# Reordering of the hand-over from the token lists to the lone blocks and first routed slots, with finer load semaphores

A Trainium2 kernel in raw Bass, reviewed for correctness before it was run.

## The reference

~~~python
import numpy as np
import jax
import jax.numpy as jnp
def _softmax(x, axis=-1):
    return jax.nn.softmax(x, axis=axis)
def _gelu(x):
    return jax.nn.gelu(x, approximate=True)
def _silu(x):
    return jax.nn.silu(x)
def _sigmoid(x):
    return jax.nn.sigmoid(x)
def _layernorm(x, axis=-1, eps=1e-05):
    m = jnp.mean(x, axis=axis, keepdims=True)
    v = jnp.var(x, axis=axis, keepdims=True)
    return (x - m) / jnp.sqrt(v + eps)
def _scatter_add(tgt, idx, src, axis=0):
    return tgt.at[idx].add(src)
def _segment_sum(src, seg, n):
    return jax.ops.segment_sum(src, seg, n)
kernel_name = 'mk_seq_preln_d1_jaxref_r4_bfeaa9'
def setup_inputs(seed: int=0):
    np.random.seed(seed)
    _w = jnp.asarray
    def _L0_attn_setup():
        import jax, jax.numpy as jnp
        import numpy as np
        from jax import lax
        DIM = 256
        B, N = (4, 1024)
        def _rmsnorm(x, gamma):
            scale = jnp.asarray(x.shape[-1], x.dtype) ** 0.5
            norm = jnp.sqrt(jnp.sum(x * x, axis=-1, keepdims=True))
            return x / jnp.maximum(norm, 1e-12) * scale * gamma
        key = jax.random.key(seed)
        k1, k2 = jax.random.split(key)
        x = jax.random.normal(k1, (B, N, DIM), dtype=jnp.float32)
        w_qkva = jax.random.normal(k2, (3 * DIM, DIM), dtype=jnp.float32) * DIM ** (-0.5)
        gamma = jnp.ones((DIM,), dtype=jnp.float32)
        return {'x': x, 'w_qkva': w_qkva, 'gamma': gamma}
    _L0_attn_in = _L0_attn_setup()
    def _L0_ffn_setup():
        import jax, jax.numpy as jnp
        import numpy as np
        D_MODEL = 256
        HIDDEN = 1024
        NUM_ROUTED = 7
        TOP_K = 2
        def _swiglu(x_flat, wg, wu, wd):
            g = jnp.einsum('nd,edh->enh', x_flat, wg)
            u = jnp.einsum('nd,edh->enh', x_flat, wu)
            h = jax.nn.silu(g) * u
            return jnp.einsum('enh,ehd->end', h, wd)
        key = jax.random.key(seed)
        ks = jax.random.split(key, 8)
        s = 0.02
        return {'x': jax.random.normal(ks[0], (4, 512, D_MODEL), jnp.float32), 'router_w': jax.random.normal(ks[1], (NUM_ROUTED, D_MODEL), jnp.float32) * s, 'w_gate': jax.random.normal(ks[2], (NUM_ROUTED, D_MODEL, HIDDEN), jnp.float32) * s, 'w_up': jax.random.normal(ks[3], (NUM_ROUTED, D_MODEL, HIDDEN), jnp.float32) * s, 'w_down': jax.random.normal(ks[4], (NUM_ROUTED, HIDDEN, D_MODEL), jnp.float32) * s, 'sw_gate': jax.random.normal(ks[5], (1, D_MODEL, HIDDEN), jnp.float32) * s, 'sw_up': jax.random.normal(ks[6], (1, D_MODEL, HIDDEN), jnp.float32) * s, 'sw_down': jax.random.normal(ks[7], (1, HIDDEN, D_MODEL), jnp.float32) * s}
    _L0_ffn_in = _L0_ffn_setup()
    _d = {'L0_attn_x': _L0_attn_in['x'], 'L0_attn_w_qkva': _L0_attn_in['w_qkva'], 'L0_attn_gamma': _L0_attn_in['gamma'], 'L0_ffn_router_w': _L0_ffn_in['router_w'], 'L0_ffn_w_gate': _L0_ffn_in['w_gate'], 'L0_ffn_w_up': _L0_ffn_in['w_up'], 'L0_ffn_w_down': _L0_ffn_in['w_down'], 'L0_ffn_sw_gate': _L0_ffn_in['sw_gate'], 'L0_ffn_sw_up': _L0_ffn_in['sw_up'], 'L0_ffn_sw_down': _L0_ffn_in['sw_down']}
    _x0 = _d['L0_attn_x']
    _d['L0_attn_x'] = jax.random.normal(jax.random.fold_in(jax.random.key(seed), 1), (4, 1024, 256), dtype=_x0.dtype)
    del _x0
    return _d
def reference(L0_attn_x, L0_attn_w_qkva, L0_attn_gamma, L0_ffn_router_w, L0_ffn_w_gate, L0_ffn_w_up, L0_ffn_w_down, L0_ffn_sw_gate, L0_ffn_sw_up, L0_ffn_sw_down):
    def _L0_attn_ref(x, w_qkva, gamma):
        import jax, jax.numpy as jnp
        import numpy as np
        from jax import lax
        DIM = 256
        B, N = (4, 1024)
        def _rmsnorm(x, gamma):
            scale = jnp.asarray(x.shape[-1], x.dtype) ** 0.5
            norm = jnp.sqrt(jnp.sum(x * x, axis=-1, keepdims=True))
            return x / jnp.maximum(norm, 1e-12) * scale * gamma
        h = _rmsnorm(x, gamma)
        qkva = jnp.einsum('bnd,ed->bne', h, w_qkva)
        q, kv, a = jnp.split(qkva, 3, axis=-1)
        a = jax.nn.sigmoid(a)
        def binary_operator(e_i, e_j):
            a_i, kv_i = e_i
            a_j, kv_j = e_j
            return (a_j * a_i, a_j * kv_i + kv_j)
        _, y = lax.associative_scan(binary_operator, (a, kv), axis=1)
        return q * y
    def _L0_ffn_ref(x, router_w, w_gate, w_up, w_down, sw_gate, sw_up, sw_down):
        import jax, jax.numpy as jnp
        import numpy as np
        D_MODEL = 256
        HIDDEN = 1024
        NUM_ROUTED = 7
        TOP_K = 2
        def _swiglu(x_flat, wg, wu, wd):
            g = jnp.einsum('nd,edh->enh', x_flat, wg)
            u = jnp.einsum('nd,edh->enh', x_flat, wu)
            h = jax.nn.silu(g) * u
            return jnp.einsum('enh,ehd->end', h, wd)
        orig_shape = x.shape
        x_flat = x.reshape(-1, orig_shape[-1])
        N = x_flat.shape[0]
        logits = x_flat @ router_w.T
        top_vals, top_idx = jax.lax.top_k(logits, TOP_K)
        top_w = jax.nn.softmax(top_vals, axis=-1)
        combine = jnp.sum(jax.nn.one_hot(top_idx, NUM_ROUTED, dtype=x.dtype) * top_w[..., None], axis=1)
        routed_out = _swiglu(x_flat, w_gate, w_up, w_down)
        mixed = jnp.einsum('end,ne->nd', routed_out, combine)
        shared_out = _swiglu(x_flat, sw_gate, sw_up, sw_down)
        mixed = mixed + jnp.mean(shared_out, axis=0)
        return mixed.reshape(orig_shape)
    x = L0_attn_x
    x = x + _L0_attn_ref(_layernorm(x, axis=-1), L0_attn_w_qkva, L0_attn_gamma)
    x = x + _L0_ffn_ref(_layernorm(x, axis=-1), L0_ffn_router_w, L0_ffn_w_gate, L0_ffn_w_up, L0_ffn_w_down, L0_ffn_sw_gate, L0_ffn_sw_up, L0_ffn_sw_down)
    return x
_drawn_inputs = setup_inputs
def setup_inputs(seed=0):
    import zlib
    import numpy as np
    out = dict(_drawn_inputs(seed))
    spreads = {'L0_attn_gamma': (1.0, 0.2)}
    factors = {'L0_ffn_router_w': 4.691,
     'L0_ffn_w_gate': 3.991,
     'L0_ffn_w_up': 3.944,
     'L0_ffn_w_down': 3.948,
     'L0_ffn_sw_gate': 2.85,
     'L0_ffn_sw_up': 2.817,
     'L0_ffn_sw_down': 2.818}
    for name, (base, spread) in spreads.items():
        noise = np.random.default_rng([zlib.crc32(name.encode()), seed]).standard_normal(out[name].shape)
        drawn = base * np.exp(spread * noise) if base else spread * noise
        out[name] = jnp.asarray(drawn.astype(out[name].dtype))
    for name, factor in factors.items():
        out[name] = (out[name] * factor).astype(out[name].dtype)
    return out
~~~

## The kernel before

This version passed the check below.

Parts that the change does not touch are left out, as marked.

~~~python
from contextlib import ExitStack
import concourse.bass as bass
from concourse import mybir
F32 = mybir.dt.float32
F32R = mybir.dt.float32r
I32 = mybir.dt.int32
ALU = mybir.AluOpType
ACT = mybir.ActivationFunctionType
AX_X = mybir.AxisListType.X
P = 128
SLOT = 256
EPS = 1e-5
TINY2 = 1e-24
LOWEST = -3.0e38
def preln_scan_moe_kernel(nc, x, w_qkva, gamma, router_w, w_gate, w_up, w_down,
                          sw_gate, sw_up, sw_down, out):
    B, S, D = x.shape
    E, _, H = w_gate.shape
    N = B * S
    TILES = N // P
    CH = 512
    CT = CH // P
    NC = N // CH
    KD = D // P
    JH = H // P
    EP = 8
    TOP = 2
    ST = SLOT // P
    SHARED = N // SLOT
    SBN = 6
    SA = SHARED - SBN
    BLOCKS = (TOP * N + E * (P - 1)) // P
    NS = E - 1
    ROUTED = (BLOCKS - NS + 1) // 2
    FULL = ROUTED * SLOT
    THR = N // P
    COLS = NS + ROUTED * ST
    FIRST_LONE = 9
    LATE = 12
    R0 = SA + NS
    LONES = [n for n in range(FIRST_LONE, R0) if n != LATE]
    assert len(LONES) == NS and R0 % 2 == 0
    assert NS % 2 == 0 and ROUTED % 2 == 0 and COLS >= BLOCKS and (BLOCKS - E) // 2 < ROUTED
    GT = 8
    CHUNKS = TOP * TILES // GT
    PAIRS = JH // 2
    WPART = KD * H
# ... lines 48 to 50 left out
    z_dram = nc.dram_tensor("z_rows", [N, D], F32).ap()
    sorted_dram = nc.dram_tensor("sorted_rows", [COLS * P, D], F32).ap()
    y_dram = nc.dram_tensor("expert_rows", [TOP * N + COLS * P, D], F32).ap()
    BK = 32
    NBK = P // BK
    LD = 16 * NBK
# ... lines 57 to 62 left out
    with ExitStack() as ctx:
# ... lines 64 to 157 left out
        DESC, SLOTS = iota_f[:, 0:EP], iota_f[0:1, EP:EP + ROUTED]
# ... lines 159 to 172 left out
        pos_i = sb("pos_i", [P, TILES], I32)
        idx_x = sb("idx_x", [P, COLS], I32)
        idx_y = sb("idx_y", [P, COLS], I32)
        owner_f = sb("owner_f", [1, NS + ROUTED])
        owner = sb("owner", [1, NS + ROUTED], I32)
        assert base[0] <= nc.sbuf_usable_end, base[0]
        ps = ctx.enter_context(nc.psum_tensor("ps", [P, 8, 512], F32))
        def sem(name):
            return ctx.enter_context(nc.semaphore(name))
        x_in = [sem(f"x_in{g}") for g in range(NC)]
        x_half = [sem("x_half0"), sem("x_half1")]
        w_in = [sem(f"w_in{part}") for part in range(3)]
        h_first = sem("h_first")
        hT_first_hi, hT_first_lo = sem("hT_first_hi"), sem("hT_first_lo")
        wT_scaled = sem("wT_scaled")
        small_in = sem("small_in")
        raw_in = [sem(f"raw_in{k}") for k in range(3)]
        lone_in = [sem(f"lone_in{i}") for i in range(NS)]
        first_in = sem("first_in")
        consts = sem("consts")
        pool_step = sem("pool_step")
        dve_step = sem("dve_step")
        prep = sem("prep")
        prep_done = sem("prep_done")
        wT_rounded = sem("wT_rounded")
        wT_split = sem("wT_split")
        mv1_taken = sem("mv1_taken")
        mv1_ready, mv2_ready = sem("mv1_ready"), sem("mv2_ready")
# ... lines 201 to 221 left out
        hot_used = sem("hot_used")
        listed = sem("listed")
        hot = sem("hot")
        pre_psum = sem("pre_psum")
        gap_ready = sem("gap_ready")
        mix_ready = sem("mix_ready")
        routed = sem("routed")
        y_free = sem("y_free")
        gath = [sem("gath0"), sem("gath1")]
# ... lines 231 to 235 left out
        whi_ready = [sem(f"whi_ready{k}") for k in range(3)]
        wlo_ready = [sem(f"wlo_ready{k}") for k in range(3)]
        gu_psum = sem("gu_psum")
        silu_ready = sem("silu_ready")
# ... lines 240 to 250 left out
        PARTS = (2, 1, 0)
        PART_BANKS = (0, 1, 6)
        WARM = (14, 4)
# ... lines 254 to 260 left out
        def col_of(i):
            return i if i < NS else NS + (i - NS) * ST
        def signals(i):
            return 16 * sum(blocks_of(k) for k in range(i % 2, i + 1, 2))
        LISTED = 3 + CHUNKS // 2
        assert LISTED == FIRST_LONE - 2
        OTHERS = 4
        GR = ST + OTHERS
        MIXES = TOP * GR
        T0 = SA * ST
        assert (SBN - 1) * OTHERS == T0
        def h32_of(par, early):
            return h32_early[:, par, :, :] if early else ps[:, 7, :].rearrange("p (j n) -> p j n", j=2)
        block = ctx.enter_context(nc.Block())
        def raw_rows(gate, up, down):
            return (gate.rearrange("(p k) h -> p k h", p=P), up.rearrange("(p k) h -> p k h", p=P),
                    down.rearrange("(j p) d -> p j d", p=P))
        raw_v = [raw[:, 0, :].rearrange("p (k h) -> p k h", k=KD),
                 raw[:, 1, :].rearrange("p (k h) -> p k h", k=KD),
                 raw[:, 2, :].rearrange("p (j d) -> p j d", j=JH)]
        def parts_of(w):
            return [w[:, 0, :].rearrange("p (k h) -> p k h", k=KD),
                    w[:, 1, :].rearrange("p (k h) -> p k h", k=KD),
                    w[:, 2, :].rearrange("p (j d) -> p j d", j=JH)]
        @block.sync
        def _(sp):
# ... lines 287 to 307 left out
            for g in range(NC - 1):
# ... lines 309 to 317 left out
                if g == 0:
                    for u in range(2):
                        load_x(u, u, z_dram, u)
            def load_w(sources, m):
                for k in (1, 0, 2):
                    sp.wait_ge(wlo_ready[k], m)
                    sp.dma_start(raw_v[k], sources[k]).then_inc(raw_in[k], 16)
            def rows_of_expert(i):
                e = sp.value_load(owner[0:1, bass.ds(i, 1)], min_val=0, max_val=E - 1)
                def of(w):
                    return w[bass.ds(e, 1)].rearrange("a r c -> (a r) c")
                return raw_rows(of(w_gate), of(w_up), of(w_down))
            def load_expert(r, m):
                load_w(rows_of_expert(r + NS), m)
            def load_all(i, dst, signal):
                sources = rows_of_expert(i)
                for k in (1, 0, 2):
                    sp.dma_start(parts_of(dst)[k], sources[k]).then_inc(signal, 16)
            def put_x(i):
                sp.wait_ge(gath[i % 2], signals(i))
                if i < NS:
                    sp.dma_start(sorted_dram[i * P:(i + 1) * P], x_stage[:, i % 2, 0, :]).then_inc(x_put[i % 2], 16)
                else:
                    sp.dma_start(rows_of(sorted_dram, i - NS + NS // ST), x_stage[:, i % 2, :, :]
                                 ).then_inc(x_put[i % 2], 16)
            def load_sorted(i):
                n = slot_of(i)
                sp.wait_ge(xT_psum, n + 1)
                sp.wait_ge(x_put[i % 2], 16 * (i // 2 + 1))
                for a in range(NBK):
                    if i < NS:
                        sp.dma_start(x_rows[a * BK:(a + 1) * BK, n % 2, 0:P // BK, :], piece_of(sorted_dram, i, P, a)
                                     ).then_inc(x_ld[n % 2], 16)
                    else:
                        sp.dma_start(x_rows[a * BK:(a + 1) * BK, n % 2, :, :],
                                     piece_of(sorted_dram, i - NS + NS // ST, SLOT, a)).then_inc(x_ld[n % 2], 16)
            def load_lone(i):
                if i >= 3:
                    sp.wait_ge(down_psum, slot_of(i - 3) + 2)
                load_all(i, w_lone[i], lone_in[i])
            def put_pair(r, par, nth):
                sp.wait_ge(gath[par], nth)
                sp.dma_start(rows_of(sorted_dram, r + NS // ST), x_stage[:, par, :, :]).then_inc(x_put[par], 16)
            def load_pair(r, par, nth):
                sp.wait_ge(x_put[par], nth)
                for a in range(NBK):
                    sp.dma_start(x_rows[a * BK:(a + 1) * BK, par, :, :],
                                 piece_of(sorted_dram, r + NS // ST, SLOT, a)).then_inc(x_ld[par], 16)
            store_z(NC - 1)
            sp.wait_ge(z_out[NC - 1], 16)
            for u in range(2):
                load_x(2 + u, 2 + u, z_dram, u)
            for n in range(4, FIRST_LONE):
                load_x(n, n, z_dram, n % 2)
            sp.wait_ge(routed, 1)
            for k in range(3):
                sp.wait_ge(wlo_ready[k], 1)
            load_lone(0)
            sp.wait_ge(listed, 1)
            for i in range(2):
                put_x(i)
                load_sorted(i)
            load_lone(1)
            put_x(2)
            load_sorted(2)
            load_lone(2)
            load_x(LATE, SA - 1, z_dram, LATE % 2)
            for i in range(3, NS):
                load_lone(i)
                put_x(i)
                load_sorted(i)
            sp.wait_ge(down_psum, LATE + 2)
            load_all(NS, w_first, first_in)
            put_x(NS)
            load_sorted(NS)
            sp.wait_ge(down_psum, slot_of(3) + 2)
            load_expert(1, 1)
            put_x(NS + 1)
            P0 = 16 * (NS // 2)
            with sp.Fori(0, ROUTED // 2 - 1) as i:
                load_pair(i * 2 + 1, 1, i * 16 + (P0 + 16))
                put_pair(i * 2 + 2, 0, i * (16 * ST) + (P0 + 32 * ST))
                load_expert(i * 2 + 2, i * 2 + 3)
                load_pair(i * 2 + 2, 0, i * 16 + (P0 + 32))
                put_pair(i * 2 + 3, 1, i * (16 * ST) + (P0 + 32 * ST))
                load_expert(i * 2 + 3, i * 2 + 4)
            load_pair(ROUTED - 1, 1, P0 + 8 * ROUTED)
# ... lines 405 to 424 left out
            for u in range(2):
                sp.wait_ge(y_out[u], signals(NS + ROUTED - 2 + u))
            for u in range(2):
                load_got(u, u)
# ... lines 429 to 436 left out
        def _(pool):
# ... lines 438 to 484 left out
            def split_lo(k, m, buf, source=raw):
                pool.wait_ge(whi_ready[k], m + 1)
                pool.tensor_tensor(w_lo[buf][:, k, :], source[:, k, :], w_hi[buf][:, k, :].bitcast(F32),
                                   ALU.subtract).then_inc(wlo_ready[k], 1)
            pool.wait_ge(pool_step, made[0])
            for g in range(3):
# ... lines 491 to 495 left out
                    scales1(g + 3)
                if 4 <= g < 7:
                    split_lo(g - 4, 0, 0)
            scales2(NC - 1)
            for g in range(NC):
                pool.wait_ge(z_out[g], 16)
            pool.wait_ge(zT_psum, 1)
            pool.memset(hot_val[:, :, :, :, :].bitcast(F32), 0.0).then_inc(hot_clear, 1)
            def gather_x(i):
                if i >= NS:
                    pool.wait_ge(xT_psum, slot_of(i) + 1)
                if i >= 2:
                    pool.wait_ge(x_put[i % 2], 16 * (i // 2))
                for t in range(blocks_of(i)):
                    c = col_of(i) + t
                    pool.indirect_dma_start(
                        x_stage[:, i % 2, t, :], None, z_dram,
                        bass.IndirectOffsetOnAxis(ap=idx_x[:, c:c + 1], axis=0),
                        bounds_check=N - 1).then_inc(gath[i % 2], 16)
            def scatter_y(i):
                if i >= 1:
                    pool.wait_ge(y_out[(i - 1) % 2], signals(i - 1))
                    pool.sem_inc(y_free, 1)
                pool.wait_ge(down_free, slot_of(i) + 2)
                for t in range(blocks_of(i)):
                    c = col_of(i) + t
                    pool.indirect_dma_start(
                        y_dram, bass.IndirectOffsetOnAxis(ap=idx_y[:, c:c + 1], axis=0),
                        y_rows[:, i % 2, t, :], None, bounds_check=TOP * N + COLS * P - 1).then_inc(y_out[i % 2], 16)
            pool.wait_ge(listed, 1)
            for i in range(4):
                gather_x(i)
            for i in range(2):
                scatter_y(i)
                gather_x(i + 4)
            for i in range(2, 4):
                scatter_y(i)
            gather_x(NS)
            split_lo(0, 1, 0, w_first)
            gather_x(NS + 1)
            scatter_y(4)
            split_lo(2, 1, 0, w_first)
            scatter_y(5)
            split_lo(0, 2, 1)
            gather_x(NS + 2)
            for r in range(ROUTED):
                if r:
                    scatter_y(NS + r - 1)
                split_lo(2, r + 2, 1 - r % 2)
                if r + 3 < ROUTED:
                    gather_x(NS + r + 3)
                if r + 3 <= ROUTED + 1:
                    split_lo(0, r + 3, r % 2)
            scatter_y(NS + ROUTED - 1)
        @block.scalar
        def _(act):
            for k, (dst, src) in enumerate((
                    (g_nat[:, :], gamma.rearrange("(k p) -> k p", p=P)),
                    (r_nat[:, :], router_w))):
                act.dma_start(dst, src).then_inc(small_in, 16)
            def h_rows(g):
                act.wait_ge(scaled1, g + 1)
# ... lines 558 to 622 left out
                cols = slice(half * WPART // 2, (half + 1) * WPART // 2)
                ins = act.activation(w_hi[buf][:, k, cols], source[:, k, cols], ACT.Copy)
                if half:
                    ins.then_inc(whi_ready[k], 1)
            def round_w(k, buf, load, half):
                if half == 0:
                    act.wait_ge(raw_in[k], load)
                round_half(k, buf, raw, half)
            def round_first(k, half):
                act.wait_ge(first_in, 48)
                round_half(k, 0, w_first, half)
            def lone(i, between=()):
                n = slot_of(i)
                for p in range(PAIRS):
                    q = n * PAIRS + p
                    par = p % 2
                    act.wait_ge(gu_psum, q + 1)
                    act.wait_ge(gated, q + 1)
                    act.activation(silu[:, par, :, 0:P], ps[:, 2 * par:2 * par + 2, 0:P], ACT.Silu
# ... lines 642 to 648 left out
                act.activation(y_rows[:, i % 2, 0, :], ps[:, 4, 0:D], ACT.Copy).then_inc(down_free, 1)
            def slot(n, u, r=None, down=None, gate_up=None, last=False, early=False, between=()):
                for p in range(PAIRS):
                    q = n * PAIRS + p
# ... lines 653 to 657 left out
                    if p == 0:
                        act.wait_ge(down_psum, n + 1)
                    act.activation(h_hi[:, 2 * p:2 * p + 2, :], h32_of(par, early), ACT.Copy
                                   ).then_inc(hhi_ready, 1)
                    if p < 2 and down is not None:
                        round_w(2, 1 - u, down, p)
                    if p == PAIRS - 2 and not last:
                        x_hi(n + 1, 1 - u)
# ... lines 666 to 671 left out
                if r is not None:
                    act.wait_ge(down_psum, n + 2)
                    act.wait_ge(y_free, r)
                    act.activation(y_rows[:, u, :, :], ps[:, 4:6, D:2 * D], ACT.Copy).then_inc(y_half, 1)
            slot(0, 0, early=True, between={1: lambda: z_rows(NC - 1), 2: zT_copy})
            slot(1, 1, early=True)
            act.wait_ge(gap_ready, 1)
            act.activation(mix_w[:, 0, :], gap[:, :], ACT.Sigmoid).then_inc(mix_ready, 1)
            act.activation(mix_w[:, 1, :], gap[:, :], ACT.Sigmoid, scale=-1.0).then_inc(mix_ready, 1)
            for n in range(2, LISTED + 1):
                slot(n, n % 2, early=True)
            slot(FIRST_LONE - 1, (FIRST_LONE - 1) % 2, last=True)
            for i in range(3):
                lone(i)
            slot(LATE, LATE % 2, last=True)
            lone(3)
            lone(4, between={0: lambda: round_first(1, 0), 1: lambda: round_first(1, 1),
                             2: lambda: round_first(0, 0), 3: lambda: round_first(0, 1)})
            def second_up(half):
# ... lines 691 to 711 left out
        def _(pe):
# ... lines 713 to 755 left out
            def route(g, bank):
# ... lines 757 to 764 left out
                last.then_inc(lg_psum, 1)
            def project(g, part, bank, signal, first=False):
                c = g % 2
                for e in range(KD):
# ... lines 769 to 771 left out
                    for i, (w, h, kd) in enumerate(terms):
                        if first and e == 0 and i == len(terms) // KD:
                            pe.wait_ge(hT_split, 1)
                        last = pe.matmul(ps[:, bank + e, :], w[:, part, kd, at:at + P], h[:, c, kd, :],
                                         start=i == 0, stop=i == len(terms) - 1)
                last.then_inc(signal, 1)
            def turn_back(g, bank):
                pe.wait_ge(o_ready, g + 1)
# ... lines 780 to 829 left out
            def list_part(c):
# ... lines 831 to 835 left out
                last.then_inc(hot_used, 1)
            def slot(n, u, buf, m=None, between=(), down=None, skip=NS):
                pe.wait_ge(x_split, n - skip + 1)
                if m is not None:
                    for k in range(2):
                        pe.wait_ge(wlo_ready[k], m + 1)
                both, hi, lo = w_both[buf], w_hi[buf], w_lo[buf]
                for p in range(PAIRS):
# ... lines 844 to 859 left out
                if m is not None:
                    pe.wait_ge(wlo_ready[2], m + 1)
                if down is None:
                    pe.wait_ge(down_free, n + 1)
                else:
                    pe.wait_ge(res_ready, NC)
                for p in range(PAIRS):
                    pe.wait_ge(h_ready, (n - skip) * PAIRS + (p + 3))
                    for j in (2 * p, 2 * p + 1):
                        for t in range(ST):
# ... lines 870 to 873 left out
                            last = pe.matmul(ps[:, 4 + t, 0:D], h_lo[:, j, t * P:(t + 1) * P],
                                             hi[:, 2, j * D:(j + 1) * D],
                                             start=False, stop=j == JH - 1)
                    if p == 0 and down is not None:
                        down()
                last.then_inc(down_psum, 1)
            def lone(i):
                n = slot_of(i)
                u = n % 2
                w = w_lone[i]
                pe.wait_ge(xT_psum, n + 3)
                pe.wait_ge(lone_in[i], 48)
                for p in range(PAIRS):
                    q = n * PAIRS + p
                    pe.wait_ge(gated, q + 1)
                    for j in (2 * p, 2 * p + 1):
                        for part in range(2):
                            o = ps[:, 2 * (p % 2) + j % 2, part * SLOT:part * SLOT + P]
                            for kd in range(KD):
                                at = kd * H + j * P
                                last = pe.matmul(o, w[:, part, at:at + P], xs_lone[:, u, kd, 0:P],
                                                 start=kd == 0, stop=kd == KD - 1)
                    last.then_inc(gu_psum, 1)
                pe.wait_ge(down_free, n + 1)
                for p in range(PAIRS):
                    pe.wait_ge(gated, n * PAIRS + p + 3)
                    for j in (2 * p, 2 * p + 1):
                        last = pe.matmul(ps[:, 4, 0:D], h_lone[:, j, 0:P], w[:, 2, j * D:(j + 1) * D],
                                         start=j == 0, stop=j == JH - 1)
                last.then_inc(down_psum, 1)
            for k in range(3):
                pe.wait_ge(wlo_ready[k], 1)
            slot(0, 0, 0, between={0: last_back, 2: lambda: last_routes(NC - 3),
                                   6: lambda: last_routes(NC - 2), JH - 1: turn_last_z},
                 down=lambda: last_routes(NC - 1), skip=0)
            slot(1, 1, 0, between={1: ranks}, skip=0)
            for n in range(2, 4):
                slot(n, n % 2, 0, skip=0)
            for n in range(4, FIRST_LONE):
                c = 2 * (n - 4)
                at = (0, 2) if n == LISTED else (1, 5)
                slot(n, n % 2, 0, skip=0, between={} if c >= CHUNKS else {
                    at[0]: lambda c=c: list_part(c), at[1]: lambda c=c: list_part(c + 1)})
            for n in range(FIRST_LONE, R0):
                if n in LONES:
                    lone(LONES.index(n))
                else:
                    slot(n, n % 2, 0, skip=lones_before(n))
            with pe.Fori(0, ROUTED // 2) as i:
                for u in range(2):
# ... lines 924 to 930 left out
        def _(dve):
# ... lines 932 to 941 left out
            step(dve.memset(keep[:, :, 0:1], 0.0))
            def collect(g, stats, signal):
                if g >= 1:
                    dve.wait_ge(signal, g)
                for k in range(CT):
                    if signal is mv1_taken and g == 0 and k % 2 == 0:
                        dve.wait_ge(x_half[k // 2], 16)
                    last = dve.bn_stats(stats[:, k, :], resid[:, g * CT + k, :])
                step(last)
            def settle(g, stats, mv, signal):
                for k in range(CT):
                    last = dve.bn_aggr(mv[:, g * CT + k, :], stats[:, k, :])
                last.then_inc(signal, 1)
                dve.wait_ge(signal, g + 1)
            def statistics(g, stats, mv, signal):
                collect(g, stats, signal)
                settle(g, stats, mv, signal)
# ... lines 959 to 971 left out
            def first_rows():
                dve.wait_ge(scaled1, 1)
                for t in range(CT):
                    dve.tensor_scalar(z_all[:, t, :], resid[:, t, :], mv1[:, t, 0:1], scale1[:, t:t + 1],
                                      ALU.subtract, ALU.mult).then_inc(h_first, 1)
            def first_lo(kd, rounded, signal):
                dve.wait_ge(rounded, 1)
                dve.tensor_tensor(hT_lo[:, 0, kd, :], ps[:, 4 + kd, :], hT_hi[:, 0, kd, :].bitcast(F32),
                                  ALU.subtract).then_inc(signal, 1)
            def h_lo_part(g):
                dve.wait_ge(hT_rounded, g + 1)
                bank = 0 if g else 4
                dve.tensor_tensor(hT_lo[:, g % 2, :, :], ps[:, bank:bank + 2, :],
                                  hT_hi[:, g % 2, :, :].bitcast(F32), ALU.subtract
                                  ).then_inc(hT_split, 1)
            def residual(g, bank=6, stats=True):
                dve.wait_ge(o_psum, g + 1)
                rows = resid[:, g * CT:(g + 1) * CT, :]
# ... lines 990 to 996 left out
            def turn_z(g):
                dve.wait_ge(z_ld, LD * (g + 1))
                if g >= 1:
                    dve.wait_ge(lg_psum, g)
# ... lines 1001 to 1163 left out
            def move_alone():
                step(dve.tensor_tensor(alone, alone,
                                       lone_to[:, :].unsqueeze(1).broadcast_to([P, TILES, EP]), ALU.mult))
                step(dve.tensor_tensor(tmp[:, :, :], tmp[:, :, :], alone, ALU.add))
            def move_spilled():
                step(dve.scalar_tensor_tensor(out=tmp[:, :, :], in0=over, scalar=spill_to[:, 0:1],
                                              in1=tmp[:, :, :], op0=ALU.mult, op1=ALU.add))
            def shift():
                step(dve.tensor_scalar(tmp[:, :, :], tmp[:, :, :], float(P * NS), None, ALU.add))
            def positions(k):
                step(dve.tensor_tensor(first[:, k, :, :], first[:, k, :, :], tmp[:, :, :], ALU.mult))
                step(dve.tensor_reduce(pos_f[:, :], first[:, k, :, :], AX_X, ALU.add))
                step(dve.tensor_scalar(pos_hi[:, k, :], pos_f[:, :], 1.0 / P, 0.5 / P - 0.5,
                                       ALU.mult, ALU.add))
                step(dve.tensor_copy(pos_i[:, :], pos_hi[:, k, :]))
                step(dve.tensor_copy(pos_hi[:, k, :], pos_i[:, :]))
                step(dve.scalar_tensor_tensor(out=pos_lo[:, k, :], in0=pos_hi[:, k, :], scalar=-float(P),
                                              in1=pos_f[:, :], op0=ALU.mult, op1=ALU.add))
            def owners():
                step(dve.tensor_tensor(owner_c[:, :, :],
                                       s_incl[0:1, 0:E].unsqueeze(1).broadcast_to([1, ROUTED, E]),
                                       SLOTS.unsqueeze(2).broadcast_to([1, ROUTED, E]), ALU.is_le))
# ... lines 1186 to 1202 left out
                step(dve.tensor_scalar(owner_f[:, :], owner_f[:, :], float(E - 1), None, ALU.min))
                dve.tensor_copy(owner[:, :], owner_f[:, :]).then_inc(routed, 1)
            def wide(a, n):
                return a.unsqueeze(2).broadcast_to([P, GT, n])
            def counts(n):
                return count_f[:, 0:n].unsqueeze(1).broadcast_to([P, GT, n])
            def hot_rows(c):
                k, t0 = c // (TILES // GT), c % (TILES // GT) * GT
                if c == 0:
# ... lines 1212 to 1225 left out
                dve.sem_inc(hot_made, 1)
            def take_lists():
                dve.wait_ge(hot_used, CHUNKS)
                step(dve.tensor_scalar(rows_f[:, 0, :], ps[:, 7, P:P + COLS], float(P), -float(P),
                                       ALU.mult, ALU.add))
                step(dve.tensor_tensor(rows_f[:, 0, :], ps[:, 7, 0:COLS], rows_f[:, 0, :], ALU.add))
                step(dve.tensor_scalar(rows_f[:, 1, :], rows_f[:, 0, :], float(N), -float(N), ALU.is_ge, ALU.mult))
                step(dve.tensor_tensor(rows_f[:, 1, :], rows_f[:, 1, :], rows_f[:, 0, :], ALU.add))
                step(dve.tensor_scalar(rows_f[:, 1, :], rows_f[:, 1, :], 0.0, None, ALU.max))
                step(dve.tensor_copy(idx_x[:, :], rows_f[:, 1, :]))
                step(dve.tensor_scalar(rows_f[:, 1, :], count_f[:, 0:COLS], float(P), float(TOP * N + P),
                                       ALU.mult, ALU.add))
                step(dve.tensor_tensor(rows_f[:, 1, :], rows_f[:, 1, :], lane[:, 0:1].broadcast_to([P, COLS]),
                                       ALU.add))
                step(dve.scalar_tensor_tensor(out=rows_f[:, 1, :], in0=rows_f[:, 0, :], scalar=0.0,
                                              in1=rows_f[:, 1, :], op0=ALU.is_lt, op1=ALU.mult))
                step(dve.tensor_tensor(rows_f[:, 0, :], rows_f[:, 0, :], rows_f[:, 1, :], ALU.add))
                dve.tensor_copy(idx_y[:, :], rows_f[:, 0, :]).then_inc(listed, 1)
            def mix(j, k, ps_, first_of=False):
                u = j % 2
# ... lines 1246 to 1259 left out
            def split_half(k, m, buf, source, half):
# ... lines 1261 to 1264 left out
                if half:
                    ins.then_inc(wlo_ready[k], 1)
            def slot(n, u, nth, up=None, routed=False, shared=None, back=None, early=False, between=(), skip=NS, turn=None):
                for p in range(PAIRS):
                    q = n * PAIRS + p
                    par = p % 2
                    dve.wait_ge(silu_ready, q + 1)
                    hq = (n - skip) * PAIRS + p
                    dve.wait_ge(h_ready, hq + (1 if early else 2))
                    dve.tensor_tensor(h32_of(par, early), ps[:, 2 * par:2 * par + 2, SLOT:2 * SLOT],
                                      silu[:, par, :, :], ALU.mult).then_inc(gated, 1)
                    if ("gated", p) in between:
                        between["gated", p]()
                    dve.wait_ge(hhi_ready, hq + 1)
                    dve.tensor_tensor(h_lo[:, 2 * p:2 * p + 2, :], h32_of(par, early),
                                      h_hi[:, 2 * p:2 * p + 2, :].bitcast(F32), ALU.subtract
                                      ).then_inc(h_ready, 1)
                    if p in between:
                        between[p]()
                    if p == PAIRS - 3 and nth is not None:
                        dve.wait_ge(x_split, n - skip + 1)
                        (turn or turn_x)(1 - u, nth)
                    if p == PAIRS - 2 and nth is not None and turn is None:
                        x_lo(n - skip + 1, 1 - u)
                if "down" in between:
                    between["down"]()
                if up is not None:
                    split_lo(1, up, u)
                if back is not None:
                    for k in range(TOP):
                        mix(back, k, range(GR if back < SBN - 1 else ST), first_of=k == 0)
                if shared is not None:
                    dve.wait_ge(down_psum, n + 2)
                    if back is not None:
                        dve.wait_ge(mixed, back * MIXES + TOP * (GR if back < SBN - 1 else ST))
                    rows = resid[:, shared * ST:shared * ST + ST, :]
                    dve.tensor_tensor(rows, ps[:, 4:6, 0:D], rows, ALU.add).then_inc(half_added, 1)
                    dve.wait_ge(half_added, shared + 1)
                    dve.tensor_tensor(rows, ps[:, 4:6, D:2 * D], rows, ALU.add).then_inc(down_free, 1)
                    dve.wait_ge(down_free, n + 2)
                if routed:
                    dve.wait_ge(y_half, n - R0 + 1)
                    dve.tensor_tensor(y_rows[:, u, :, :], ps[:, 4:6, 0:D], y_rows[:, u, :, :], ALU.add
                                      ).then_inc(down_free, 1)
            def lone(i, between=()):
                n = slot_of(i)
                nth = LD * ((n + 1) // 2 + 1)
                for p in range(PAIRS):
                    par = p % 2
# ... lines 1314 to 1332 left out
            def logits_and_z():
                take_logits(NC - 3, 7)
                turn_z(NC - 2)
            slot(0, 0, LD, shared=0, early=True, skip=0, between={
                ("gated", 0): lambda: statistics2(NC - 1), 1: logits_and_z,
                2: lambda: take_logits(NC - 2, 7), "down": choices})
            def bases_and_places():
                rank_bases()
                places()
            def rows_of_first():
                shift()
                positions(0)
            slot(1, 1, 2 * LD, shared=1, early=True, skip=0, between={
                0: rank_totals, 1: rank_blocks, 2: rank_halves, "down": bases_and_places})
            slot(2, 0, 2 * LD, shared=2, early=True, skip=0, between={
                0: find_alone, 1: move_alone, 2: move_spilled, "down": rows_of_first})
            def lists(n):
                c = 2 * (n - 3)
                hot_cols(c)
                hot_rows(c + 1)
                hot_cols(c + 1)
                if n == 4:
                    positions(1)
                if n == 5:
                    owners()
            for n in range(3, LISTED):
                slot(n, n % 2, LD * (n // 2 + 1 + n % 2), shared=n, early=True, skip=0,
                     between={0: lambda n=n: hot_rows(2 * (n - 3)), "down": lambda n=n: lists(n)})
            n = LISTED
            slot(n, n % 2, LD * (n // 2 + 1 + n % 2), shared=n, early=True, skip=0, between={1: take_lists})
            n = FIRST_LONE - 1
            slot(n, n % 2, LD * (n // 2 + 1 + n % 2), shared=n, skip=0, turn=turn_lone)
            for i in range(3):
                lone(i)
            n = LATE
            slot(n, n % 2, LD * (n // 2 + 1 + n % 2), shared=SA - 1, skip=3, turn=turn_lone)
            lone(3)
            lone(4, between={2: lambda: split_half(1, 1, 0, w_first, 0), 3: lambda: split_half(1, 1, 0, w_first, 1)})
            lone(5)
            slot(R0, 0, LD * (R0 // 2 + 1), up=3, routed=True, between={
                0: lambda: split_half(1, 2, 1, raw, 0), 1: lambda: split_half(1, 2, 1, raw, 1)})
            slot(R0 + 1, 1, LD * (R0 // 2 + 2), up=4, routed=True)
            R2 = R0 // 2
            with dve.Fori(1, ROUTED // 2 - 1) as i:
                for u in range(2):
                    slot(i * 2 + (R0 + u), u, i * LD + LD * (R2 + 1 + u), up=i * 2 + (3 + u), routed=True)
            B0 = NB0 // 2
            slot(NB0 - 2, 0, LD * B0, up=ROUTED + 1, routed=True)
            slot(NB0 - 1, 1, LD * (B0 + 1), routed=True)
            dve.wait_ge(mix_ready, TOP)
            for j in range(SBN):
                n = NB0 + j
                slot(n, j % 2, LD * (n // 2 + 1 + n % 2) if j < SBN - 1 else None, shared=SA + j, back=j)
_INS = ['L0_attn_x', 'L0_attn_w_qkva', 'L0_attn_gamma', 'L0_ffn_router_w', 'L0_ffn_w_gate',
        'L0_ffn_w_up', 'L0_ffn_w_down', 'L0_ffn_sw_gate', 'L0_ffn_sw_up', 'L0_ffn_sw_down']
def kernel(**inputs):
# ... lines 1389 to 1394 left out
    for name in _INS:
        a = _np.ascontiguousarray(inputs[name])
        arrays[f"in_{name}_dram"] = a
        args.append(nc.dram_tensor(f"in_{name}_dram", a.shape, _mybir.dt.from_np(a.dtype), kind="ExternalInput").ap())
    shape = inputs['L0_attn_x'].shape
    args.append(nc.dram_tensor("out_0_dram", shape, _mybir.dt.float32, kind="ExternalOutput").ap())
# ... lines 1401 to 1404 left out
~~~

## The change

The change shortens the gap around the lone blocks. `listed` is raised once for the gather indices and again for the scatter indices, so gathers start sooner, and `owners` and the position arithmetic move to other gaps in the shared slots. The lone and first-expert weight loads get separate semaphores, so gate/up work need not wait for the down weights. On the SP and Pool queues, staging of sorted rows runs further ahead of the weight loads, including the gathers for the first two routed slots.

~~~diff
--- before.py
+++ after.py
@@ -187,9 +187,10 @@
         wT_scaled = sem("wT_scaled")
         small_in = sem("small_in")
         raw_in = [sem(f"raw_in{k}") for k in range(3)]
         lone_in = [sem(f"lone_in{i}") for i in range(NS)]
-        first_in = sem("first_in")
+        lone_down_in = [sem(f"lone_down_in{i}") for i in range(NS)]
+        first_in = [sem(f"first_in{k}") for k in range(3)]
         consts = sem("consts")
         pool_step = sem("pool_step")
         dve_step = sem("dve_step")
         prep = sem("prep")
@@ -328,12 +329,12 @@
                     return w[bass.ds(e, 1)].rearrange("a r c -> (a r) c")
                 return raw_rows(of(w_gate), of(w_up), of(w_down))
             def load_expert(r, m):
                 load_w(rows_of_expert(r + NS), m)
-            def load_all(i, dst, signal):
+            def load_all(i, dst, signals):
                 sources = rows_of_expert(i)
                 for k in (1, 0, 2):
-                    sp.dma_start(parts_of(dst)[k], sources[k]).then_inc(signal, 16)
+                    sp.dma_start(parts_of(dst)[k], sources[k]).then_inc(signals[k], 16)
             def put_x(i):
                 sp.wait_ge(gath[i % 2], signals(i))
                 if i < NS:
                     sp.dma_start(sorted_dram[i * P:(i + 1) * P], x_stage[:, i % 2, 0, :]).then_inc(x_put[i % 2], 16)
@@ -353,9 +354,9 @@
                                      piece_of(sorted_dram, i - NS + NS // ST, SLOT, a)).then_inc(x_ld[n % 2], 16)
             def load_lone(i):
                 if i >= 3:
                     sp.wait_ge(down_psum, slot_of(i - 3) + 2)
-                load_all(i, w_lone[i], lone_in[i])
+                load_all(i, w_lone[i], (lone_in[i], lone_in[i], lone_down_in[i]))
             def put_pair(r, par, nth):
                 sp.wait_ge(gath[par], nth)
                 sp.dma_start(rows_of(sorted_dram, r + NS // ST), x_stage[:, par, :, :]).then_inc(x_put[par], 16)
             def load_pair(r, par, nth):
@@ -368,32 +369,37 @@
             for u in range(2):
                 load_x(2 + u, 2 + u, z_dram, u)
             for n in range(4, FIRST_LONE):
                 load_x(n, n, z_dram, n % 2)
-            sp.wait_ge(routed, 1)
-            for k in range(3):
-                sp.wait_ge(wlo_ready[k], 1)
-            load_lone(0)
             sp.wait_ge(listed, 1)
             for i in range(2):
                 put_x(i)
                 load_sorted(i)
+            for k in range(3):
+                sp.wait_ge(wlo_ready[k], 1)
+            sp.wait_ge(routed, 1)
+            load_lone(0)
+            for i in range(2, 4):
+                put_x(i)
             load_lone(1)
-            put_x(2)
             load_sorted(2)
             load_lone(2)
             load_x(LATE, SA - 1, z_dram, LATE % 2)
-            for i in range(3, NS):
-                load_lone(i)
-                put_x(i)
-                load_sorted(i)
+            load_lone(3)
+            load_sorted(3)
+            put_x(4)
+            load_lone(4)
+            put_x(5)
+            load_sorted(4)
+            load_lone(5)
+            load_sorted(5)
+            put_x(NS)
             sp.wait_ge(down_psum, LATE + 2)
             load_all(NS, w_first, first_in)
-            put_x(NS)
             load_sorted(NS)
+            put_x(NS + 1)
             sp.wait_ge(down_psum, slot_of(3) + 2)
             load_expert(1, 1)
-            put_x(NS + 1)
             P0 = 16 * (NS // 2)
             with sp.Fori(0, ROUTED // 2 - 1) as i:
                 load_pair(i * 2 + 1, 1, i * 16 + (P0 + 16))
                 put_pair(i * 2 + 2, 0, i * (16 * ST) + (P0 + 32 * ST))
@@ -501,9 +507,9 @@
                 pool.wait_ge(z_out[g], 16)
             pool.wait_ge(zT_psum, 1)
             pool.memset(hot_val[:, :, :, :, :].bitcast(F32), 0.0).then_inc(hot_clear, 1)
             def gather_x(i):
-                if i >= NS:
+                if i >= NS + 2:
                     pool.wait_ge(xT_psum, slot_of(i) + 1)
                 if i >= 2:
                     pool.wait_ge(x_put[i % 2], 16 * (i // 2))
                 for t in range(blocks_of(i)):
@@ -524,16 +530,17 @@
                         y_rows[:, i % 2, t, :], None, bounds_check=TOP * N + COLS * P - 1).then_inc(y_out[i % 2], 16)
             pool.wait_ge(listed, 1)
             for i in range(4):
                 gather_x(i)
+            pool.wait_ge(listed, 2)
             for i in range(2):
                 scatter_y(i)
                 gather_x(i + 4)
-            for i in range(2, 4):
-                scatter_y(i)
+            scatter_y(2)
             gather_x(NS)
+            gather_x(NS + 1)
+            scatter_y(3)
             split_lo(0, 1, 0, w_first)
-            gather_x(NS + 1)
             scatter_y(4)
             split_lo(2, 1, 0, w_first)
             scatter_y(5)
             split_lo(0, 2, 1)
@@ -628,9 +635,9 @@
                 if half == 0:
                     act.wait_ge(raw_in[k], load)
                 round_half(k, buf, raw, half)
             def round_first(k, half):
-                act.wait_ge(first_in, 48)
+                act.wait_ge(first_in[k], 16)
                 round_half(k, 0, w_first, half)
             def lone(i, between=()):
                 n = slot_of(i)
                 for p in range(PAIRS):
@@ -881,9 +888,9 @@
                 n = slot_of(i)
                 u = n % 2
                 w = w_lone[i]
                 pe.wait_ge(xT_psum, n + 3)
-                pe.wait_ge(lone_in[i], 48)
+                pe.wait_ge(lone_in[i], 32)
                 for p in range(PAIRS):
                     q = n * PAIRS + p
                     pe.wait_ge(gated, q + 1)
                     for j in (2 * p, 2 * p + 1):
@@ -893,8 +900,9 @@
                                 at = kd * H + j * P
                                 last = pe.matmul(o, w[:, part, at:at + P], xs_lone[:, u, kd, 0:P],
                                                  start=kd == 0, stop=kd == KD - 1)
                     last.then_inc(gu_psum, 1)
+                pe.wait_ge(lone_down_in[i], 16)
                 pe.wait_ge(down_free, n + 1)
                 for p in range(PAIRS):
                     pe.wait_ge(gated, n * PAIRS + p + 3)
                     for j in (2 * p, 2 * p + 1):
@@ -1169,11 +1177,12 @@
                 step(dve.scalar_tensor_tensor(out=tmp[:, :, :], in0=over, scalar=spill_to[:, 0:1],
                                               in1=tmp[:, :, :], op0=ALU.mult, op1=ALU.add))
             def shift():
                 step(dve.tensor_scalar(tmp[:, :, :], tmp[:, :, :], float(P * NS), None, ALU.add))
-            def positions(k):
+            def pick(k):
                 step(dve.tensor_tensor(first[:, k, :, :], first[:, k, :, :], tmp[:, :, :], ALU.mult))
                 step(dve.tensor_reduce(pos_f[:, :], first[:, k, :, :], AX_X, ALU.add))
+            def halves_of(k):
                 step(dve.tensor_scalar(pos_hi[:, k, :], pos_f[:, :], 1.0 / P, 0.5 / P - 0.5,
                                        ALU.mult, ALU.add))
                 step(dve.tensor_copy(pos_i[:, :], pos_hi[:, k, :]))
                 step(dve.tensor_copy(pos_hi[:, k, :], pos_i[:, :]))
@@ -1231,9 +1240,11 @@
                 step(dve.tensor_tensor(rows_f[:, 0, :], ps[:, 7, 0:COLS], rows_f[:, 0, :], ALU.add))
                 step(dve.tensor_scalar(rows_f[:, 1, :], rows_f[:, 0, :], float(N), -float(N), ALU.is_ge, ALU.mult))
                 step(dve.tensor_tensor(rows_f[:, 1, :], rows_f[:, 1, :], rows_f[:, 0, :], ALU.add))
                 step(dve.tensor_scalar(rows_f[:, 1, :], rows_f[:, 1, :], 0.0, None, ALU.max))
-                step(dve.tensor_copy(idx_x[:, :], rows_f[:, 1, :]))
+                dve.tensor_copy(idx_x[:, :], rows_f[:, 1, :]).then_inc(listed, 1)
+            def take_targets():
+                dve.wait_ge(listed, 1)
                 step(dve.tensor_scalar(rows_f[:, 1, :], count_f[:, 0:COLS], float(P), float(TOP * N + P),
                                        ALU.mult, ALU.add))
                 step(dve.tensor_tensor(rows_f[:, 1, :], rows_f[:, 1, :], lane[:, 0:1].broadcast_to([P, COLS]),
                                        ALU.add))
@@ -1340,9 +1351,10 @@
                 rank_bases()
                 places()
             def rows_of_first():
                 shift()
-                positions(0)
+                pick(0)
+                halves_of(0)
             slot(1, 1, 2 * LD, shared=1, early=True, skip=0, between={
                 0: rank_totals, 1: rank_blocks, 2: rank_halves, "down": bases_and_places})
             slot(2, 0, 2 * LD, shared=2, early=True, skip=0, between={
                 0: find_alone, 1: move_alone, 2: move_spilled, "down": rows_of_first})
@@ -1350,17 +1362,18 @@
                 c = 2 * (n - 3)
                 hot_cols(c)
                 hot_rows(c + 1)
                 hot_cols(c + 1)
+            for n in range(3, LISTED):
+                between = {0: lambda n=n: hot_rows(2 * (n - 3)), "down": lambda n=n: lists(n)}
+                if n == 3:
+                    between[2] = lambda: pick(1)
                 if n == 4:
-                    positions(1)
-                if n == 5:
-                    owners()
-            for n in range(3, LISTED):
-                slot(n, n % 2, LD * (n // 2 + 1 + n % 2), shared=n, early=True, skip=0,
-                     between={0: lambda n=n: hot_rows(2 * (n - 3)), "down": lambda n=n: lists(n)})
+                    between[2] = lambda: halves_of(1)
+                slot(n, n % 2, LD * (n // 2 + 1 + n % 2), shared=n, early=True, skip=0, between=between)
             n = LISTED
-            slot(n, n % 2, LD * (n // 2 + 1 + n % 2), shared=n, early=True, skip=0, between={1: take_lists})
+            slot(n, n % 2, LD * (n // 2 + 1 + n % 2), shared=n, early=True, skip=0, between={
+                1: take_lists, 2: take_targets, "down": owners})
             n = FIRST_LONE - 1
             slot(n, n % 2, LD * (n // 2 + 1 + n % 2), shared=n, skip=0, turn=turn_lone)
             for i in range(3):
                 lone(i)
~~~

## The check

The check is the build for the chip, then a run in the instruction-level simulator with its race detector on. The run must end, and the outputs must be finite and agree with the reference within bounds. The ways it can end:

A. it passes
B. a data race: two accesses to the same memory (SBUF, PSUM or DRAM) that nothing orders, a PSUM bank conflict among them
C. a semaphore race: a wait that different increments can meet, or an increment or clear that is not ordered with a wait and can change what the wait sees
D. deadlock or hang: instructions wait on each other for ever, whether the build finds the cycle, the simulator stops, or the run times out
E. NaN or inf turns up in an output or on the way
F. wrong values: finite, but they differ from the reference by more than the check allows
G. a read of memory that was never written or still holds another tile's data, or an access out of bounds
H. the build refuses the kernel: no space, an operand or instruction that the hardware rules do not allow, or a check of the builder such as low-precision accumulation
I. the chip stops the program with an error

## The review, before the run

Constants: NS = 6, ST = 2, R0 = 16, LONES = [9, 10, 11, 13, 14, 15], LATE = 12, LD = 64, ROUTED = 32, P0 = 48. Blocks 6 and 7 are routed slots 16 and 17.

**Weight semaphores.** `load_all` issues parts 1, 0, 2. Parts 1 and 0 bring `lone_in[i]` to 32 and part 2 brings `lone_down_in[i]` to 16. PE waits for 32 before gate/up and 16 before down. Reuse of `w_lone` is still held by `down_psum`. `first_in[k]` gets 16, and the splits of `w_first` follow through `whi_ready[k]`. The parameter `signals` hides the function only inside `load_all`. Safe.

**`listed`.** The `idx_x` copy raises it to 1. DVE waits for that before `take_targets` overwrites `rows_f[:, 1, :]`, and the `idx_y` copy raises it to 2. Pool waits for 2 before any scatter. The two increments are ordered. Safe.

**DVE moves.** `pick(1)` runs in slot 3 and `halves_of(1)` in slot 4 pair 2. The first reader of k = 1 is `hot_rows(4)` in slot 5. `owners` finishes in slot 7, and SP waits for `routed` before every `value_load`. Hidden aliasing is a small doubt.

**Deadlock.** `put_x(2)` and `put_x(3)` need only puts 0 and 1. `put_x(4)` and `put_x(5)` need lones 0 and 1, whose weights are already issued. `gather_x(6)` and `gather_x(7)` need puts 4 and 5 and `scatter_y(2)`, hence lone 2. No cycle found.

**`x_put` and `gath`.** `load_sorted(2..6)` wait for 32, 32, 48, 48, 64, each matched by puts already issued. The first `load_pair` waits for `x_put[1]` at 64, which is `put_x(7)`. `put_x(7)` waits for `gath[1]` at 80. The counts agree.

**`x_rows`: least trusted.** Its two halves alternate by slot parity. The load for slot n must follow DVE's turn of slot n-2. `load_sorted` states this as `sp.wait_ge(xT_psum, n + 1)`. PE's `xT_psum, n + 3` for slot n's own data shows an offset of two, so n + 1 means slot n-2 has been turned.

`load_pair` has no such wait. It waits only on `x_put[par]`. Its protection came from `gather_x`, whose `xT_psum` wait passed through `gath`, the put and `x_put`. The guard is now `if i >= NS + 2:`, so blocks 6 and 7 both lose it.

Block 6 is still covered, because `load_sorted(NS)` waits for `xT_psum` at 17. Block 7 is loaded by the first loop trip, `load_pair(i * 2 + 1, 1, i * 16 + (P0 + 16))`. It writes `x_rows[:, 1]` for slot 17 and needs `xT_psum >= 18`, the turn of slot 15. That turn happens in DVE's slot 14, `lone(4)`.

What SP has seen by then:
- `xT_psum >= 17`: slot 14 turned.
- `down_psum >= 15`: PE finished slot 13.
- `wlo_ready[k] >= 1` in `load_expert(1, 1)`: true since before slot 0.
- `gath[1] >= 80` and `x_put[1] >= 64`: the gather now follows only `scatter_y(2)`, which is slot 11, and `put_x(5)`.

None of these implies the turn of slot 15. The old Pool order also placed `gather_x(NS + 1)` after `split_lo(0, 1, 0, w_first)`, and that ordering is gone too.

So the slot 17 DMA is unordered with DVE's read of slot 15's rows.

DVE waits for 8 × 64 = 512 for slot 15, while `load_pair` can already be adding towards 576. The DMA touches `x_rows` before it increments, so the memory conflict should be reported first. Later blocks keep the wait, since `gather_x(8)` needs `xT_psum >= 19`.

Numerics are unchanged. Without a detector, bad timing would put slot 17's rows into the last lone block.

Chances: A 12%, B 59%, C 19%, D 3%, E 1%, F 3%, G 2%, H 1%, I 0%.

Forecast: B.

## The result

The version failed with a data race.

~~~text
RaceCondition: Single-core race (core 0)
WRITE(x_rows_58) without proper synchronization with prior op READ(x_rows_58) which is DVE instruction #496, but this WRITE is only synchronized with DVE instructions through #493. The current op is SDMA packets on HWDGE queue of SP (qSPDynamicHW) engines 0,1,2,3,4,5,6,7,8,9,10,11,12,13,14,15 (#151 on engine 0).
Prior Instruction I-6745 : DVE StreamTranspose wait:S[x_ld1]>=512 out=[dt.float32@xs_lone_93_set+512:[[1024, 128], [1, 128]]] in=[dt.float32@x_rows_58_set+512:[[1024, 128], [2, 128]]] 
Current Instruction I-491 :  SP DMACopy out=[dt.float32@x_rows_58_set+512:[[1024, 32], [64, 8], [1, 64]], R64[SP_bcreg0_lo:SP_bcreg0_hi]] in=[dt.float32@sorted_rows_set:R[SP_tmp_489][[256, 32], [8192, 8], [1, 64]], R64[SP_bcreg0_lo:SP_bcreg0_hi]] queue=qSPDynamicHW mode=Copy oob_is_err=True cce_op=AluOpType.bypass single_packet=False ant_dge_precooked=True  update:S[x_ld1]+=16
~~~

## The repair

A later version passed the same check. Against the failing version:

~~~diff
--- before.py
+++ after.py
@@ -393,18 +393,19 @@
             load_lone(5)
             load_sorted(5)
             put_x(NS)
             sp.wait_ge(down_psum, LATE + 2)
             load_all(NS, w_first, first_in)
             load_sorted(NS)
             put_x(NS + 1)
             sp.wait_ge(down_psum, slot_of(3) + 2)
             load_expert(1, 1)
+            sp.wait_ge(xT_psum, slot_of(NS + 1) + 1)
             P0 = 16 * (NS // 2)
             with sp.Fori(0, ROUTED // 2 - 1) as i:
                 load_pair(i * 2 + 1, 1, i * 16 + (P0 + 16))
                 put_pair(i * 2 + 2, 0, i * (16 * ST) + (P0 + 32 * ST))
                 load_expert(i * 2 + 2, i * 2 + 3)
                 load_pair(i * 2 + 2, 0, i * 16 + (P0 + 32))
                 put_pair(i * 2 + 3, 1, i * (16 * ST) + (P0 + 32 * ST))
                 load_expert(i * 2 + 3, i * 2 + 4)
             load_pair(ROUTED - 1, 1, P0 + 8 * ROUTED)
~~~

## Why

The fault is the loosened guard in `gather_x`, `if i >= NS + 2:` in place of `if i >= NS:`. The wait it drops held back a later write that has no guard of its own.

With NS = 6, ST = 2 and R0 = 16, block 7 is routed slot 17. It is loaded by the first statement of the SP loop, `load_pair(i * 2 + 1, 1, i * 16 + (P0 + 16))`. `load_pair` waits only for `sp.wait_ge(x_put[par], nth)`. On the first trip that is `x_put[1]` at 48 + 16 = 64, reached by the puts of blocks 1, 3, 5 and 7. It then writes half 1 of `x_rows`, the half that slot 15 used. Nothing in `load_pair` asks whether slot 15's rows have been read.

Before the change the answer came through a chain. `gather_x(7)` waited for `xT_psum` at `slot_of(7) + 1` = 18. Its completion raised `gath[1]` to 80, `put_x(NS + 1)` waited for 80, and the put raised `x_put[1]` to 64.

The count 18 means that slot 15 has been turned. PE waits for `n + 3` before using slot n's own data, and 15 + 3 = 18. The change removes the first link. `gather_x(NS + 1)` now follows `scatter_y(2)`, which is slot 11. The old Pool order, with `split_lo(0, 1, 0, w_first)` ahead of `gather_x(NS + 1)`, is gone too; the printed code does not show whether that order alone would have covered the turn.

The other waits on SP do not replace it:
- `load_sorted(NS)` waits for `xT_psum` at 17, which covers slot 14.
- `sp.wait_ge(down_psum, slot_of(3) + 2)` is 15, which covers slot 13.
- `load_expert(1, 1)` waits for `wlo_ready[k]` at 1, reached before PE's slot 0.

The message matches this. The prior operation is a DVE StreamTranspose from `x_rows_58` into `xs_lone_93`, waiting for `S[x_ld1]>=512`. Slots 1, 3, 5, 7, 9, 11, 13 and 15 each add LD = 64 to `x_ld[1]`, and 8 × 64 = 512, so this is the turn of slot 15, a lone block.

The current operation is an SP copy of 32 partitions and 8 row groups from `sorted_rows` at a register address. It writes the same half and adds 16 to `x_ld1`. That is the shape of a piece in `load_pair`.

It belongs to the first trip. The second trip's half-1 load depends on `gather_x(9)`, which still waits for `xT_psum` at 20. "Only synchronized with DVE instructions through #493" while the read is #496 says that SP's knowledge of DVE stops just short of that turn.

The repair is one line, `sp.wait_ge(xT_psum, slot_of(NS + 1) + 1)`, ahead of the loop. It makes SP wait for 18 before the first `load_pair`, so slot 15 has been read. Since that turn waited for `x_ld1` at 512, `load_sorted(5)`'s writes have landed too.

It cures the fault, because it orders the writer after the reader. It leaves the early gathers in place. Blocks 8 and later still get the wait through `gather_x`, and block 6 through `load_sorted(NS)`.

The split weight semaphores, the two-step `listed`, and the moves of `owners`, `pick` and `halves_of` stay as they were. The repaired version passed with them, so they have no part in the fault.

The evidence does not settle what DVE #493 is, nor whether any value was wrong. The detector recorded the read as the earlier operation, and no output comparison is shown.

## On a chip

Yes, it could do harm: if DVE is late, slot 17's rows overwrite slot 15's before the turn, and the last lone block computes on wrong rows with no error raised. This rests on the code, where no wait separates the two. How often the timing would go wrong is not shown.

## The review in hindsight

The review was right in letter, place and mechanism. The deciding step was to ask what `load_pair` itself waits for: "It waits only on `x_put[par]`. Its protection came from `gather_x`, whose `xT_psum` wait passed through `gath`, the put and `x_put`." It then took the two blocks that lose the guard one at a time. Block 6 was cleared by `load_sorted(NS)`, and block 7 was left with a need for 18 that no listed wait met.

The count of 512 on `x_ld[1]` for slot 15 and the first loop trip both agree with the tool's message. It also expected the memory conflict to be reported first, and that is what was reported. The run shows no flaw in this chain.

## What to carry to other kernels

Before loosening a wait so that a producer can run ahead, list every buffer that the wait protected through the chain of semaphores behind it, not only the buffer that the producer writes. Here a wait on a gather into `x_stage` was also a guard on a later write to `x_rows`. When the same transfer is written twice, as a straight-line helper and as a loop helper, compare their waits: `load_sorted` carried its own `xT_psum` wait and `load_pair` did not. At the seam between the two, count the first loop trip by hand.
